# A change to a kernel

A Trainium2 kernel in raw Bass. Each change is traced through the code before it is run; then its result is given, and at the end why.

## The kernel

This version passes the check below. Parts that the changes do not touch are left out, as marked.

~~~python
import concourse.bass as bass
from concourse import mybir
from contextlib import ExitStack
F32 = mybir.dt.float32
F32R = mybir.dt.float32r
I32 = mybir.dt.int32
ALU = mybir.AluOpType
ACT = mybir.ActivationFunctionType
AX = mybir.AxisListType
P = 128
LQ = 256
QT = LQ // P
DM = 512
MC = DM // P
LK = 4096
NDCA = 16
KDIM = 256
KC = KDIM // P
H = 16
HD = 32
G = 4
NG = H // G
NB = 8
TB = LK // P // NB
# ... lines 25 to 27 left out
SCALE = float(HD) ** -0.5
def two_part(t):
    return t.bitcast(F32)
class Pools:
# ... lines 32 to 38 left out
    def sb(self, name, shape, dt=F32):
        return self.ctx.enter_context(self.nc.sbuf_tensor(name, shape, dt))
    def ps(self, name, shape):
        return self.ctx.enter_context(self.nc.psum_tensor(name, shape, F32))
    def sem(self, name):
        self.sems.append(self.nc.alloc_semaphore(name))
        return self.sems[-1]
    def chain(self, eng, name):
        sem, count = self.sem(name), [0]
        def link(ins):
            count[0] += 1
            ins.then_inc(sem, 1)
            eng.wait_ge(sem, count[0])
        return link
def bc(ap, axis, n):
    ap = ap.unsqueeze(axis)
# ... lines 55 to 64 stand in the diff
        aggr = p.sb("x_aggr", [P, QT, 2])
        xr = p.sb("x_rstd", [P, QT])
        mhalf = p.sb("minus_half", [P, 32])
        cin = p.sb("ctx_in", [P, NB, TB, KDIM])
        wkv = p.sb("w_kv", [P, KC, 2 * DM])
        wsp = p.sb("w_kv_parts", [P, 2, KC, 2 * DM], F32R)
# ... lines 71 to 77 stand in the diff
        qb = p.sb("qn_b", [P, HD])
        dw = p.sb("kn_dca_w", [NDCA, HD])
        db = p.sb("kn_dca_b", [NDCA, HD])
        mean = p.sb("w_mean", [P, MC * H])
        q = p.sb("q", [P, QT * H, HD])
        qsq = p.sb("q_sq", [P, QT * H, HD])
        qv = p.sb("q_var", [P, QT * H])
        qs = p.sb("q_stack", [P, QT, H, 3 * HD], F32R)
        spare = cin[:].rearrange("p b t c -> p (b t c)")
        qall = spare[0:3 * HD, 0:H * LQ].rearrange("p (h l) -> p h l", h=H).bitcast(F32R)
# ... lines 88 to 93 stand in the diff
        kdv = p.sb("k_dca_var", [NDCA, H])
        kdb = p.sb("k_dca_blocks", [P, NG, G * NDCA])
        sd = p.sb("s_dca", [P, QT * H, NDCA])
        sm = p.sb("s_dca_max", [P, QT * H])
        ssum = p.sb("s_dca_sum", [P, QT * H])
        mkd = p.sb("mask_k_dca", [P, G, NDCA])
        mvd = p.sb("mask_v_dca", [G * NDCA, G, HD])
        rep = p.sb("repeat_dca", [NDCA, G, NDCA])
# ... lines 102 to 116 stand in the diff
        block = ctx.enter_context(nc.Block())
# ... lines 118 to 143 stand in the diff
            act.dma_start(qb[:], io["L0_xattn_qn_b"].partition_broadcast(P)).then_inc(par_in, 16)
            act.dma_start(dw[:], io["L0_xattn_kn_dca_w"].partition_broadcast(NDCA)).then_inc(par_in, 16)
            act.dma_start(db[:], io["L0_xattn_kn_dca_b"].partition_broadcast(NDCA)).then_inc(par_in, 16)
            for h in range(G):
# ... lines 148 to 163 stand in the diff
                               ACT.Copy).then_inc(qst_ready, 1)
            for i in range(2):
                act.wait_ge(qT_ps, i + 1)
                act.activation(qT[:, 2 * i:2 * i + 2, :], psb[i][:].rearrange("p (c l) -> p c l", c=2), ACT.Copy).then_inc(qT_ready, 1)
# ... lines 168 to 170 left out
        def _(pool):
            link = p.chain(pool, "pool_chain")
            link(pool.memset(keep.ident[:], 0.0))
            link(pool.affine_select(out=keep.ident[:], in_=keep.ident[:], compare_op=ALU.not_equal, fill=1.0, base=0,
                                    pattern=[[-1, P]], channel_multiplier=1))
            pool.memset(mhalf[:], -0.5).then_inc(mask_done, 1)
            pool.wait_ge(mask_done, 1)
            pool.wait_ge(var_ready, 1)
            pool.tensor_tensor(xr[:], xr[:], mhalf[:, 0:QT], ALU.pow).then_inc(rstd_ready, 1)
# ... lines 180 to 196 left out
            pool.memset(keep.eps[:], 0.0).then_inc(mask_done, 1)
            pool.wait_ge(var_ready, 2)
            pool.tensor_tensor(qv[:], qv[:], mhalf[:, 0:QT * H], ALU.pow).then_inc(rstd_ready, 1)
            pool.wait_ge(var_ready, 3)
            pool.tensor_tensor(kdv[:], kdv[:], mhalf[0:NDCA, 0:H], ALU.pow).then_inc(rstd_ready, 1)
# ... lines 202 to 212 stand in the diff
                link(dve.bn_aggr(aggr[:, t, :], stat[:, t, :]))
            dve.tensor_scalar(xr[:], aggr[:, :, 1], 1e-5, None, ALU.add).then_inc(var_ready, 1)
            def low(b):
# ... lines 216 to 277 stand in the diff
            dve.wait_ge(mask_done, 2)
            dve.wait_ge(kdT_ps, 1)
            for g in range(NG):
                dve.tensor_tensor(kdb[:, g, :].rearrange("p (h k) -> p h k", h=G),
                                  bc(psa[0][:, g * NDCA:(g + 1) * NDCA], 1, G), mkd[:], ALU.mult).then_inc(blocks_ready, 1)
            dve.wait_ge(vrep_ps, 1)
            for g in range(NG):
                dve.tensor_tensor(vdb[:, g, :], psa[1][0:G * NDCA, g * P:(g + 1) * P],
                                  mvd[:].rearrange("p h d -> p (h d)"), ALU.mult).then_inc(blocks_ready, 1)
            dve.wait_ge(sd_ps, 1)
            s3 = psa[0][:].rearrange("p (h k) -> p h k", k=NDCA)
            link(dve.tensor_reduce(sm[:], s3, AX.X, ALU.max))
            dve.tensor_tensor(sd[:], s3, bc(sm[:], 2, NDCA), ALU.subtract).then_inc(sdm_ready, 1)
            dve.wait_ge(sde_ready, 1)
            link(dve.tensor_reduce(ssum[:], sd[:], AX.X, ALU.add))
            link(dve.reciprocal(ssum[:], ssum[:]))
            dve.tensor_tensor(sd[:], sd[:], bc(ssum[:], 2, NDCA), ALU.mult).then_inc(pd_ready, 1)
            for i in range(2):
                dve.wait_ge(pdT_ps, i + 1)
                dve.tensor_copy(pdT[:, 2 * i:2 * i + 2, :], psb[i][0:G * NDCA, :].rearrange("p (c l) -> p c l", c=2)).then_inc(pdT_ready, 1)
            for i in range(2):
                dve.wait_ge(cd_ps, i + 1)
                dve.tensor_copy(dcaT[:, 2 * i:2 * i + 2, :], psa[i][:].rearrange("p (c l) -> p c l", c=2)).then_inc(keep.dca_done, 1)
# ... lines 301 to 307 stand in the diff
                for t in range(TB):
# ... lines 309 to 314 stand in the diff
                    last = pe.transpose(psa[c // 2][:, (c % 2) * LQ + t * P:(c % 2) * LQ + (t + 1) * P],
# ... lines 316 to 331 stand in the diff
                    pe.wait_ge(qst_ready, b - 1)
                for hh in range(2):
                    for t in range(QT):
                        last = pe.transpose(psa[b % 2][0:3 * HD, hh * LQ + t * P:hh * LQ + (t + 1) * P],
                                            two_part(qs[:, t, 2 * b + hh, :]), keep.ident[:])
                last.then_inc(qst_ps, 1)
            pe.wait_ge(kdc_ready, 1)
            for g in range(NG):
                for t in range(QT):
                    src = q[:, t * H + g * G:t * H + (g + 1) * G, :].rearrange("p h d -> p (h d)")
                    last = pe.transpose(psb[g // 2][:, (g % 2) * LQ + t * P:(g % 2) * LQ + (t + 1) * P], src, keep.ident[:])
                if g % 2:
                    last.then_inc(qT_ps, 1)
            pe.wait_ge(kd_ready, 1)
            pe.wait_ge(mask_done, 2)
            pe.wait_ge(qst_ready, NB)
# ... lines 348 to 350 left out
            pe.matmul(psa[1][0:G * NDCA, :], rep[:].rearrange("p h k -> p (h k)"), kd[:, DM:], start=True, stop=True).then_inc(vrep_ps, 1)
            pe.wait_ge(blocks_ready, 2 * NG)
            pe.wait_ge(qT_ready, 2)
            for t in range(QT):
                for g in range(NG):
                    at = (t * NG + g) * G * NDCA
# ... lines 357 to 359 left out
            for g in range(NG):
                for t in range(QT):
                    src = sd[:, t * H + g * G:t * H + (g + 1) * G, :].rearrange("p h k -> p (h k)")
                    last = pe.transpose(psb[g // 2][0:G * NDCA, (g % 2) * LQ + t * P:(g % 2) * LQ + (t + 1) * P], src, keep.ident[:])
# ... lines 364 to 366 left out
            for g in range(NG):
                last = pe.matmul(psa[g // 2][:, (g % 2) * LQ:(g % 2 + 1) * LQ], vdb[:, g, :], pdT[:, g, :], start=True, stop=True)
                if g % 2:
                    last.then_inc(cd_ps, 1)
# ... lines 371 to 384 stand in the diff
        kv = p.sb("k_var", [P, NB, TB * G])
        kn = keep.x1[:, 0, :].rearrange("p (t n) -> p t n", t=TB)
        ktf = keep.x1[:, 1, :]
        PR = 4
        pr = p.sb("probs", [P, PR, 2, LQ])
        prs = p.sb("probs_pair_sum", [P, 2, 2 * LQ])
        mx = p.sb("row_max", [P, QT, NB])
# ... lines 392 to 395 left out
        mhalf = p.sb("minus_half2", [P, TB * G])
        epst = p.sb("k_eps", [P, TB * G])
        ones = p.sb("ones_hd", [P, HD])
        ps_e = [p.ps(f"ps_e{i}", [P, 2 * LQ]) for i in range(2)]
        ps_m = [p.ps(f"ps_m{i}", [P, BK]) for i in range(2)]
        ps_o = [p.ps(f"ps_o{i}", [P, 2 * LQ]) for i in range(2)]
        ps_kv = p.ps("ps_kv", [P, BK])
# ... lines 403 to 421 stand in the diff
        def keys_in(b):
            return min(BK, KEYS - b * BK)
        def tile_keys(t):
            return min(P, KEYS - t * P)
# ... lines 426 to 428 left out
        at = lambda k, lag: (k - lag) // 2 if k is not None and k >= lag and (k - lag) % 2 == 0 and (k - lag) // 2 < NB else None
        SQ, RED, POW, NORM, TURN, HIGH, LOW = 2,3,4,8,9,10,11
        TURNS = 2 * NB + LOW
# ... lines 432 to 435 left out
        def stack_high(sp, h, c):
            ks = slice(c * 2 * BK, (c + 1) * 2 * BK)
            hr = slice(h * HD, (h + 1) * HD)
            for row in (0, 2 * HD):
                sp.dma_start(two_part(kst[h % 2][row:row + HD, ks]), two_part(kth[hr, ks])).then_inc(kst_in[h % 2][c], 16)
        def stack_low(sp, h, c):
            ks = slice(c * 2 * BK, (c + 1) * 2 * BK)
            hr = slice(h * HD, (h + 1) * HD)
            sp.dma_start(two_part(kst[h % 2][HD:2 * HD, ks]), two_part(ktl[hr, ks])).then_inc(kst_in[h % 2][c], 16)
        def stack(sp, h, c):
            stack_high(sp, h, c)
            stack_low(sp, h, c)
# ... lines 448 to 472 stand in the diff
                        stack_high(sp, 0, c)
# ... lines 474 to 489 stand in the diff
                stack(sp, 1, c)
                sp.wait_ge(s["v_evac"], 4 * (c + 1))
                copy_v(c)
            group(0, True)
            with sp.Fori(1, NG - 1) as g:
                group(g, True)
# ... lines 496 to 503 stand in the diff
                pool.wait_ge(s["kss_ready"], gp * NB + b + 1)
                pool.tensor_tensor(kv[:, b, :], kv[:, b, :], epst[:], ALU.add).then_inc(s["kvar_ready"], 1)
                pool.wait_ge(s["kvar_ready"], gp * NB + b + 1)
                pool.tensor_tensor(kv[:, b, :], kv[:, b, :], mhalf[:], ALU.pow).then_inc(s["krstd_ready"], 1)
            def group(g, more):
                for h in range(G):
                    n = g * G + h
                    for u in range(UN):
                        k = turn_in(h, u)
                        if more and at(k, POW) is not None:
                            rstd(g + 1, at(k, POW))
                        if u % 2 and u < UN - 1:
                            pair = u // 2
                            pool.wait_ge(s["p_ready"], n * UN + u + 1)
                            wait(pool, "sum_ready", n * 4 + pair // 2)
                            pool.tensor_tensor(prs[:, pair % 2, :], pr[:, (u - 1) % PR].rearrange("p t l -> p (t l)"),
# ... lines 520 to 525 stand in the diff
            group(NG - 1, False)
        @block.scalar
        def _(act):
            def values(gp, hv, first):
                act.wait_ge(s["kv_evac"], gp * HV + hv + 1)
# ... lines 531 to 533 left out
                act.activation(vnew[:, 2 * hv:2 * hv + 2, :].rearrange("p t (h d) -> p t h d", d=HD), src[:, :, :, HD:], ACT.Copy).then_inc(s["v_evac"], 1)
            def square(gp, b):
                act.wait_ge(s["kv_evac"], gp * HV + 2 * b + 2)
                wait(act, "kss_ready", gp * NB + b)
                act.activation(ksq[:], kc[:, b % KR], ACT.Square, scale=HD ** -0.5).then_inc(s["ksq_ready"], 1)
            def high(gp, b, first):
                bank = KTB[first][b % len(KTB[first])]
                act.wait_ge(s["kt_ps"], gp * NB + b + 1)
                wait(act, "ktlo_ready", gp * NB + b)
                if not first and b % 2 == 0:
                    act.wait_ge(kst_in[1][b // 2], gp * 96)
                act.activation(ktf, bank[:], ACT.Identity, bias=keep.knb[:], scale=keep.knw[:]).then_inc(s["ktf_ready"], 1)
                act.activation(kth[:, b * BK:(b + 1) * BK], bank[:], ACT.Identity, bias=keep.knb[:], scale=keep.knw[:]).then_inc(s["kthi_ready"], 1)
            def out_parts(n, h):
# ... lines 548 to 550 left out
                act.activation(o[:], ps_o[h % 2][:], ACT.Copy).then_inc(s["o_ready"], 1)
            def head_out(g, n, h):
# ... lines 553 to 555 left out
                rows = slice(h * HD, (h + 1) * HD)
                act.activation(og[rows].rearrange("p t l -> p (t l)"), ps_o[h % 2][rows, :], ACT.Copy).then_inc(s["og_ready"], 1)
            def group(g, more):
                for h in range(G):
                    n = g * G + h
                    before = isinstance(n, int) and n == 0
                    for u in range(UN):
# ... lines 563 to 577 left out
                        if more and k is not None and k < HV:
                            values(g + 1, k, False)
                        if more and at(k, SQ) is not None:
                            square(g + 1, at(k, SQ))
# ... lines 582 to 588 stand in the diff
                if at(k, SQ) is not None:
                    square(0, at(k, SQ))
                if at(k, HIGH) is not None:
                    high(0, at(k, HIGH), True)
            group(0, True)
            with act.Fori(1, NG - 1) as g:
                group(g, True)
            group(NG - 1, False)
            out_parts(NG * G - 1, G - 1)
            head_out(NG - 1, NG * G - 1, G - 1)
        @block.vector
        def _(dve):
            def evacuate(gp, hv, first):
                dve.wait_ge(s["kv_ps"], gp * HV + hv + 1)
                src = KVB[first][hv % len(KVB[first])][:].rearrange("p (t h e) -> p t h e", t=2, e=2 * HD)
                bias = bc(bg[:].rearrange("p (h e) -> p h e", e=2 * HD), 1, 2)
                if hv % 2 == 0 and not (first and hv // 2 < KR):
                    dve.wait_ge(s["kn_ready"], gp * NB + hv // 2 - KR + 1)
                half = slice(hv % 2 * 2 * G, (hv % 2 + 1) * 2 * G)
                dve.tensor_tensor(kc[:, hv // 2 % KR, half, :].rearrange("p (t h) d -> p t h d", t=2), src[:, :, :, 0:HD],
                                  bias[:, :, :, 0:HD], ALU.add).then_inc(s["kv_evac"], 1)
            def reduce(gp, b):
                dve.wait_ge(s["ksq_ready"], gp * NB + b + 1)
                dve.tensor_reduce(kv[:, b, :], ksq[:], AX.X, ALU.add).then_inc(s["kss_ready"], 1)
            def norm(gp, b):
                dve.wait_ge(s["krstd_ready"], gp * NB + b + 1)
                wait(dve, "kt_ps", gp * NB + b)
                dve.tensor_tensor(kn.rearrange("p t (h d) -> p (t h) d", d=HD), kc[:, b % KR], bc(kv[:, b, :], 2, HD), ALU.mult).then_inc(s["kn_ready"], 1)
            def low(gp, b, first):
                dve.wait_ge(s["kthi_ready"], gp * NB + b + 1)
                if not first and b % 2 == 0:
                    dve.wait_ge(kst_in[1][b // 2], gp * 96)
                ks = slice(b * BK, (b + 1) * BK)
                dve.tensor_tensor(ktl[:, ks], ktf, two_part(kth[:, ks]), ALU.subtract).then_inc(s["ktlo_ready"], 1)
# ... lines 623 to 635 left out
            def minus_max(n):
# ... lines 637 to 641 left out
                dve.tensor_tensor(mp[:, :, 1], nm[:], two_part(mp[:, :, 0]), ALU.subtract).then_inc(s["mp_ready"], 1)
            def max_rows(n, h):
                dve.wait_ge(s["mt_ps"], n + 1)
                dve.tensor_copy(qg[3 * HD:, h, :], ps_m[0][0:2, 0:LQ]).then_inc(s["qm_ready"], 1)
            def normalise(g):
# ... lines 647 to 653 left out
                dve.tensor_tensor(keep.ctxT[:, bass.ts(g, LQ)], og[:, 0, :], og[:, 1, :], ALU.mult).then_inc(s["cx_ready"], 1)
                yield
            def group(g, more):
                for h in range(G):
                    n = g * G + h
                    for u in range(UN):
# ... lines 660 to 670 left out
                            for m in max_units(u, 1):
                                row_max(n + 1, m)
                        if h == 0 and u == 7:
# ... lines 674 to 680 stand in the diff
            for u in range(MXU):
                row_max(0, u)
            minus_max(0)
            max_rows(0, 0)
            group(0, True)
            with dve.Fori(1, NG - 1) as g:
                group(g, True)
            group(NG - 1, False)
            for _ in normalise(NG - 1):
                pass
        @block.tensor
        def _(pe):
            def project(gp, hv, first):
                if hv == 0:
                    pe.wait_ge(s["wg_in"], gp * 32 + 32)
                bank = KVB[first][hv % len(KVB[first])]
                wait(pe, "v_evac", gp * HV + hv + 1 - len(KVB[first]))
# ... lines 698 to 702 left out
                last.then_inc(s["kv_ps"], 1)
            def turn(gp, b, first):
                bank = KTB[first][b % len(KTB[first])]
                pe.wait_ge(s["kn_ready"], gp * NB + b + 1)
                wait(pe, "kthi_ready", gp * NB + b + 1 - len(KTB[first]))
                for t in range(TB):
                    last = pe.transpose(bank[:, t * P:(t + 1) * P], kn[:, t, :], keep.ident[:])
                last.then_inc(s["kt_ps"], 1)
            def max_unit(g, h, n, u):
                kb, t = divmod(u, QT)
                m = keys_in(kb)
                if u == 0:
                    pe.wait_ge(q_in[h], g * 16 + 16)
# ... lines 716 to 754 left out
            def fold(n, h):
                pe.wait_ge(s["o_ready"], n + 1)
                rows = slice(h * HD, (h + 1) * HD)
                pe.matmul(ps_o[h % 2][rows, :], keep.fold[:], o[:], start=True, stop=True).then_inc(s["f_ready"], 1)
# ... lines 759 to 786 left out
                        for m in max_units(u, 1) if ahead else ():
                            unit_of(m)
            def finish(g, n, h):
# ... lines 790 to 796 stand in the diff
                if at(k, TURN) is not None:
                    turn(0, at(k, TURN), True)
            for u in range(MXU):
# ... lines 800 to 805 stand in the diff
            group(NG - 1, False)
            finish(NG - 1, NG * G - 1, G - 1)
            fold(NG * G - 1, G - 1)
def project_attention(nc, io, keep, d_scr):
    with ExitStack() as ctx:
# ... lines 811 to 814 left out
        c = p.sb("ctx_sum", [P, NG * LQ])
        dca = p.sb("dca_again", [P, NG * LQ])
        ps = [p.ps(f"ps_wo{t}", [P, DM]) for t in range(QT)]
        dca_in = p.sem("dca_in")
        wo_in, xb_in, xb_ready, c_ready, wo_ps = (p.sem(n) for n in ("wo_in", "xb_in", "xb_ready", "c_ready", "wo_ps"))
        block = ctx.enter_context(nc.Block())
        @block.sync
        def _(sp):
            sp.dma_start(dca[:], d_scr).then_inc(dca_in, 16)
            sp.dma_start(wo[:], io["L0_xattn_Wo"].rearrange("(c p) n -> p c n", p=P)).then_inc(wo_in, 16)
            sp.dma_start(bo[:], io["L0_xattn_bo"].partition_broadcast(P)).then_inc(xb_in, 16)
            sp.dma_start(x[:], io["x"].rearrange("o (t p) d -> p (o t) d", p=P)).then_inc(xb_in, 16)
        @block.vector
        def _(dve):
            dve.wait_ge(dca_in, 16)
            dve.tensor_tensor(c[:], keep.ctxT[:], dca[:], ALU.add).then_inc(c_ready, 1)
            dve.wait_ge(xb_in, 32)
            dve.tensor_tensor(x[:], x[:], bc(bo[:], 1, QT), ALU.add).then_inc(xb_ready, 1)
            dve.wait_ge(xb_ready, 1)
            for t in range(QT):
                dve.wait_ge(wo_ps, t + 1)
                dve.tensor_tensor(keep.x1[:, t, :], ps[t][:], x[:, t, :], ALU.add).then_inc(keep.x1_ready, 1)
# ... lines 837 to 849 left out
CT = DI // P
XT = (DI + 2 * NS) // P
# ... lines 852 to 862 left out
def load_expert(sp, io, keep, g, j):
    full = (FT - 1) * P
    for n, w, t in (("g", io["L0_ffn_gate_proj_w"], keep.wg[j]), ("u", io["L0_ffn_up_proj_w"], keep.wu[j])):
        sp.dma_start(t[:, 0:FT - 1, :], w[bass.ds(g, 1), 0:full, :].rearrange("o (i p) d -> p (o i) d", p=P)).then_inc(keep.w_in[n, j], 16)
        sp.dma_start(t[0:FI - full, FT - 1, :], w[bass.ds(g, 1), full:, :].rearrange("o p d -> p (o d)")).then_inc(keep.w_in[n, j], 16)
    sp.dma_start(keep.wd[j][:], io["L0_ffn_down_proj_w"][bass.ds(g, 1), :, :].rearrange("o (c p) i -> p (o c) i", p=P)).then_inc(keep.w_in["d", j], 16)
def mixer_projections(nc, io, keep):
    with ExitStack() as ctx:
        p = Pools(nc, ctx)
        stat = p.sb("u_stat", [P, QT, 6])
        aggr = p.sb("u_aggr", [P, QT, 2])
        ur = p.sb("u_rstd", [P, QT])
        un = p.sb("u", [P, QT, DM])
        mhalf = p.sb("minus_half3", [P, QT])
# ... lines 877 to 899 left out
        s = {n: p.sem("m_" + n) for n in names.split()}
        w_in = [p.sem(f"w_rows_in{i}") for i in range(2)]
# ... lines 902 to 905 left out
        def _(sp):
            sp.dma_start(wdt[:], wv[(CT + XT) * P:, :]).then_inc(s["wd_in"], 16)
            rows = wv[0:(CT + XT) * P, :].rearrange("(i j p) d -> i j p d", j=2, p=P)
            for j in range(2):
                sp.dma_start(w[:, j, :], rows[NZ, j]).then_inc(w_in[j], 16)
            sp.dma_start(cw[:], io["L0_attn_conv_w"].rearrange("(c p) k -> p c k", p=P)).then_inc(s["conv_in"], 16)
            sp.dma_start(cb[:], io["L0_attn_conv_b"].rearrange("(c p) -> p c", p=P), allow_slow_non_contiguous=True).then_inc(s["conv_in"], 16)
            sp.dma_start(dtb[:], io["L0_attn_dt_bias"].partition_broadcast(P)).then_inc(keep.mix_par_in, 16)
# ... lines 914 to 918 left out
            def load_w(i, row):
                for j in range(2):
                    sp.wait_ge(s["wT_ps"], 2 * i + j - 1)
                    sp.dma_start(w[:, j, :], rows[row, j]).then_inc(w_in[j], 16)
# ... lines 923 to 980 left out
        def _(dve):
# ... lines 982 to 1000 left out
            def conv(i):
                for k in range(TAPS):
                    for j in range(2):
# ... lines 1004 to 1006 left out
                        if k == 0:
# ... lines 1008 to 1010 left out
                            ins = dve.tensor_scalar(cv[:, j, 0, :], src, taps[:, 0:1], cb[:, bass.ts(m, 1)], ALU.mult, ALU.add)
                        else:
                            dve.wait_ge(s["conv_ready"], (i * TAPS + k - 1) * 2 + j + 1)
                            ins = dve.scalar_tensor_tensor(cv[:, j, k, :], src, taps[:, k:k + 1], cv[:, j, k - 1, :], ALU.mult, ALU.add)
# ... lines 1015 to 1091 left out
def mixer(nc, io, keep):
    with ExitStack() as ctx:
# ... lines 1094 to 1107 left out
        mhalf = p.sb("minus_half4", [P, QT])
# ... lines 1109 to 1272 left out
def route(nc, io, keep):
    with ExitStack() as ctx:
        p = Pools(nc, ctx)
        stat = p.sb("h_stat", [P, QT, 6])
        aggr = p.sb("h_aggr", [P, QT, 2])
        hr = p.sb("h_rstd", [P, QT])
        hn = p.sb("h_norm", [P, QT, DM])
        mhalf = p.sb("minus_half5", [P, QT])
# ... lines 1281 to 1291 left out
        sm = p.sb("router_sum", [P, QT])
# ... lines 1293 to 1451 left out
INNER = [min(P, FI - i * P) for i in range(FT)]
# ... lines 1453 to 1491 left out
def experts(nc, io, keep):
    with ExitStack() as ctx:
# ... lines 1494 to 1509 left out
        rows = INNER
# ... lines 1511 to 1535 left out
        def _(dve):
# ... lines 1537 to 1543 left out
            def turn(g, j, more):
# ... lines 1545 to 1547 left out
                for i in range(FT):
                    r = rows[i]
                    dve.wait_ge(s["sg_ready"], g * FT + i + 1)
                    dve.tensor_tensor(ac[0:r, i, :], sg[0:r, i, :], ps_gu[(j * FT + i) % 2][0:r, LQ:], ALU.mult).then_inc(s["ac_ready"], 1)
# ... lines 1552 to 1554 left out
                    dve.tensor_tensor(al[0:r, i, :], ac[0:r, i, :], two_part(ah[0:r, i, :]), ALU.subtract).then_inc(s["al_ready"], 1)
# ... lines 1556 to 1561 left out
                for t in range(QT):
                    dve.wait_ge(s["y_ps"], g * QT + t + 1)
                    weight = keep.scal[:, bass.ds(g + t * FG, 1)]
                    dve.scalar_tensor_tensor(keep.x1[:, t, :], ps_y[t][:], weight, keep.x1[:, t, :], ALU.mult, ALU.add).then_inc(s["y_read"], 1)
# ... lines 1566 to 1623 left out
def declare_experts(f, keep):
    two = lambda name, shape: [f.sb(f"{name}{i}", shape, F32R) for i in range(2)]
    keep.gh, keep.gl = two("gate_T_hi", [P, MC, FI]), two("gate_T_lo", [P, MC, FI])
    keep.uh, keep.ul = two("up_T_hi", [P, MC, FI]), two("up_T_lo", [P, MC, FI])
    keep.dh, keep.dl = two("down_T_hi", [P, FT, DM]), two("down_T_lo", [P, FT, DM])
    keep.ps_t = [f.ps(f"ps_wt_{i}", [P, DM]) for i in range(2)]
    keep.wt_ps, keep.wt_hi, keep.wt_lo = f.sem("f_wt_ps"), f.sem("f_wt_hi"), f.sem("f_wt_lo")
    keep.hT = f.sb("h_T", [P, MC, LQ])
    keep.muT = f.sb("mask_up_T", [P, DM])
    keep.softz = f.sb("group_softmax_rows", [P, FG * LQ])
    keep.scal = f.sb("group_weight", [P, QT * FG])
    keep.muT_ready, keep.scal_ready, keep.softz_ready = f.sem("muT_ready"), f.sem("scal_ready"), f.sem("softz_ready")
def build_program(nc, io, out):
    with ExitStack() as ctx:
        p = Pools(nc, ctx)
        keep = Keep()
        keep.ident = p.sb("ident", [P, P])
        keep.x1 = p.sb("x1", [P, QT, DM])
        keep.x1_ready, keep.kn_in, keep.dca_done = p.sem("x1_ready"), p.sem("kn_in"), p.sem("dca_done")
        keep.x2_ready = p.sem("x2_ready")
        q_scr = nc.dram_tensor("q_scratch", [3 * HD, H, LQ], F32).ap()
        w_scr = nc.dram_tensor("w_scratch", [P, 2, KC, 2 * DM], F32).ap()
        b_scr = nc.dram_tensor("b_scratch", [P, 2 * DM], F32).ap()
        d_scr = nc.dram_tensor("dca_scratch", [P, NG * LQ], F32).ap()
        with ExitStack() as actx:
# ... lines 1649 to 1652 left out
            keep.knb = a.sb("kn_b", [P, 1])
            keep.ctxT = a.sb("attn_T", [P, NG * LQ])
            with ExitStack() as cctx:
# ... lines 1656 to 1661 stand in the diff
        with ExitStack() as fctx:
            f = Pools(nc, fctx)
            two = lambda name, shape: [f.sb(f"{name}{i}", shape) for i in range(2)]
            keep.wg, keep.wu, keep.wd = two("gate_rows_", [P, FT, DM]), two("up_rows_", [P, FT, DM]), two("down_rows_", [P, MC, FI])
            keep.w_in = {(n, j): f.sem(f"{n}_in{j}") for n in "gud" for j in range(2)}
            with ExitStack() as mctx:
# ... lines 1668 to 1674 left out
                keep.ones = m.sb("ones", [P, P])
# ... lines 1676 to 1678 left out
                keep.mix_par_in, keep.wo_in, keep.dAU_ready = m.sem("mix_par_in"), m.sem("w_out_in"), m.sem("dAU_ready")
# ... lines 1680 to 1684 left out
        with ExitStack() as ectx:
            done = Pools(nc, ectx).sem("done")
            block = ectx.enter_context(nc.Block())
            @block.sync
            def _(sp):
                sp.dma_start(out.rearrange("o (t p) d -> p (o t) d", p=P), keep.x1[:]).then_inc(done, 16)
                sp.wait_ge(done, 16)
# ... lines 1692 to 1701 left out
    io = {n: nc.dram_tensor(n, a.shape, mybir.dt.from_np(a.dtype), kind="ExternalInput").ap() for n, a in arrays.items()}
# ... lines 1703 to 1706 left out
~~~

## The check

Each version is built for the chip and then run in the instruction-level simulator with its race detector on. The run must end, and the outputs must be finite and agree with the reference within bounds. A version can fail by a data race, a semaphore race, a deadlock, NaN or inf, wrong values, a read of memory that it has not written, or a refusal by the build. The simulator fills memory that was never written with NaN and refuses most reads of bytes that still belong to an earlier tile. The race detector takes semaphore waits and drains, with what follows from them, as order. Queue order serves between TensorE's matmuls and transposes, except in the row-tile case below; on another engine it does not order a compute instruction's write after an earlier compute instruction's read, whatever the distance. It also counts as data races, when nothing orders them, two engines on one PSUM bank and 32-partition quadrant, reads included; two matmuls from different row tiles of one tiling mode into one bank and quadrant; and two Pool instructions in which different Q7 cores both read or both write the same 16 partitions, the cores being counted from each operand's start partition. A wait on an engine's compute instruction covers its earlier compute instructions. Most reads of SBUF or PSUM bytes last written under another tensor's name are refused, padding included.

## Change 1, to the kernel above

~~~diff
--- before.py
+++ after.py
@@ -55,10 +55,16 @@
     shape = list(ap.shape)
     shape[axis] = n
     return ap.to_broadcast(shape)
+def load_group_weights(sp, keep, w_scr, b_scr, g):
+    sp.dma_start(two_part(keep.wg[:]), w_scr[:, :, :, bass.ts(g, 2 * P)]).then_inc(keep.wg_in, 16)
+    sp.dma_start(keep.bg[:], b_scr[:, bass.ts(g, 2 * P)]).then_inc(keep.wg_in, 16)
+def load_head_queries(sp, keep, q_scr, g, h):
+    sp.dma_start(two_part(keep.qg[0:3 * HD, h, :]), q_scr[:, bass.ds(g * G + h, 1), :].rearrange("p h l -> p (h l)")).then_inc(keep.q_in[h], 16)
 def prepare_attention(nc, io, keep, q_scr, w_scr, b_scr, d_scr):
     with ExitStack() as ctx:
         p = Pools(nc, ctx)
-        x = p.sb("x_in", [P, QT, DM])
+        x = keep.x1
+        dcaT = keep.ctxT[:].rearrange("p (g l) -> p g l", g=NG)
         xn = p.sb("x_norm", [P, QT, DM])
         xT = p.sb("x_norm_T", [P, MC, LQ])
         stat = p.sb("x_stat", [P, QT, 6])
@@ -71,7 +77,6 @@
         wq = p.sb("w_q", [P, MC, DM])
         bq = p.sb("b_q", [P, DM])
         bkv = p.sb("b_kv", [P, 2 * DM])
-        dcaT = p.sb("dca_T", [P, NG, LQ])
         wd = p.sb("w_dca", [P, KC, 2 * DM])
         bd = p.sb("b_dca", [NDCA, 2 * DM])
         qw = p.sb("qn_w", [P, HD])
@@ -88,6 +93,7 @@
         pdT = spare[0:G * NDCA, H * LQ:(H + 4) * LQ].rearrange("p (g l) -> p g l", g=NG)
         qT = spare[:, (H + 4) * LQ:(H + 8) * LQ].rearrange("p (g l) -> p g l", g=NG)
         vdb = spare[0:G * NDCA, (H + 8) * LQ:(H + 10) * LQ].rearrange("p (g n) -> p g n", g=NG)
+        yd = p.sb("y_dca", [NDCA, KDIM])
         ydT = p.sb("y_dca_T", [P, KC, NDCA])
         kd = p.sb("kv_dca", [NDCA, 2 * DM])
         kdsq = p.sb("k_dca_sq", [NDCA, H, HD])
@@ -102,15 +108,15 @@
         psc = [p.ps(f"ps_ctx{i}", [P, KC, BK]) for i in range(2)]
         psa = [p.ps(f"ps_a{i}", [P, DM]) for i in range(2)]
         psb = [p.ps(f"ps_b{i}", [P, DM]) for i in range(2)]
-        x_in, mask_done, pool_aux = p.sem("x_in_"), p.sem("masks_done"), p.sem("pool_aux")
+        x_in, yd_in, mask_done = p.sem("x_in_"), p.sem("yd_in"), p.sem("masks_done")
         ctx_in = [p.sem(f"ctx_in{b}") for b in range(NB)]
         wkv_in, wq_in, wd_in, par_in = p.sem("wkv_in"), p.sem("wq_in"), p.sem("wd_in"), p.sem("par_in")
         cT_ready, chi_ready, clo_ready = p.sem("cT_ready"), p.sem("chi_ready"), p.sem("clo_ready")
         var_ready, rstd_ready = p.sem("var_ready"), p.sem("rstd_ready")
-        xn_ready, xT_ps, xT_ready = p.sem("xn_ready"), p.sem("xT_ps"), p.sem("xT_ready")
-        wq_ready, q_ps, qc_ready, qsq_ready = p.sem("wq_ready"), p.sem("q_ps"), p.sem("qc_ready"), p.sem("qsq_ready")
-        q_ready, qst_ps, qst_ready, qT_ps, qT_ready = (p.sem(n) for n in ("q_ready", "qst_ps", "qst_ready", "qT_ps", "qT_ready"))
-        wsp_ready, scr_out = p.sem("wsp_ready"), p.sem("scr_out")
+        xn_ready, qh_ready, xT_ps, xT_ready = p.sem("xn_ready"), p.sem("qh_ready"), p.sem("xT_ps"), p.sem("xT_ready")
+        wq_ready, wkc_ready, wsh_ready, wd_ready, ydT_ps, q_ps, qc_ready, qsq_ready = p.sem("wq_ready"), p.sem("wkc_ready"), p.sem("wsh_ready"), p.sem("wd_ready"), p.sem("ydT_ps"), p.sem("q_ps"), p.sem("qc_ready"), p.sem("qsq_ready")
+        qn_ready, q_ready, qst_ps, qst_ready, qT_ps, qT_ready = (p.sem(n) for n in ("qn_ready", "q_ready", "qst_ps", "qst_ready", "qT_ps", "qT_ready"))
+        wsp_ready, scr_out, q_out, d_out = p.sem("wsp_ready"), p.sem("scr_out"), p.sem("q_out"), p.sem("d_out")
         yd_ready, kd_ps, kdc_ready, kdsq_ready, kd_ready = (p.sem(n) for n in ("yd_ready", "kd_ps", "kdc_ready", "kdsq_ready", "kd_ready"))
         kdT_ps, vrep_ps, blocks_ready, sd_ps, sdm_ready, sde_ready = (p.sem(n) for n in ("kdT_ps", "vrep_ps", "blocks_ready", "sd_ps", "sdm_ready", "sde_ready"))
         pd_ready, pdT_ps, pdT_ready, cd_ps = (p.sem(n) for n in ("pd_ready", "pdT_ps", "pdT_ready", "cd_ps"))
@@ -118,26 +124,32 @@
         @block.sync
         def _(sp):
             sp.dma_start(x[:], io["x"].rearrange("o (t p) d -> p (o t) d", p=P)).then_inc(x_in, 16)
+            sp.dma_start(wq[:], io["L0_xattn_Wq"].rearrange("(c p) n -> p c n", p=P)).then_inc(wq_in, 16)
+            sp.dma_start(bq[:], io["L0_xattn_bq"].partition_broadcast(P)).then_inc(wq_in, 16)
             for b in range(NB):
                 src = io["ctx_1024"][0, b * BK:(b + 1) * BK, :].rearrange("(t p) c -> p t c", p=P)
                 sp.dma_start(cin[:, b], src).then_inc(ctx_in[b], 16)
             sp.wait_ge(wsp_ready, 1)
             sp.dma_start(w_scr, two_part(wsp[:])).then_inc(scr_out, 16)
+            sp.dma_start(b_scr, bkv[:]).then_inc(scr_out, 16)
+            sp.wait_ge(scr_out, 32)
+            load_group_weights(sp, keep, w_scr, b_scr, 0)
             sp.wait_ge(qst_ready, NB)
-            sp.dma_start(q_scr, two_part(qall)).then_inc(scr_out, 16)
-            sp.dma_start(b_scr, bkv[:]).then_inc(scr_out, 16)
+            sp.dma_start(q_scr, two_part(qall)).then_inc(q_out, 16)
+            sp.wait_ge(q_out, 16)
+            for h in range(G):
+                load_head_queries(sp, keep, q_scr, 0, h)
             sp.wait_ge(keep.dca_done, 2)
-            sp.dma_start(d_scr, dcaT[:].rearrange("p g l -> p (g l)")).then_inc(scr_out, 16)
-            sp.wait_ge(scr_out, 64)
+            sp.dma_start(d_scr, keep.ctxT[:]).then_inc(d_out, 16)
+            sp.wait_ge(d_out, 16)
         @block.scalar
         def _(act):
             w3 = lambda a: a.rearrange("(c p) n -> p c n", p=P)
+            act.dma_start(yd[:], io["ctx_1024"][0, LK - NDCA:, :]).then_inc(yd_in, 16)
             act.dma_start(wkv[:, :, 0:DM], w3(io["L0_xattn_Wk"])).then_inc(wkv_in, 16)
             act.dma_start(wkv[:, :, DM:], w3(io["L0_xattn_Wv"])).then_inc(wkv_in, 16)
             act.dma_start(bkv[:, 0:DM], io["L0_xattn_bk"].partition_broadcast(P)).then_inc(wkv_in, 16)
             act.dma_start(bkv[:, DM:], io["L0_xattn_bv"].partition_broadcast(P)).then_inc(wkv_in, 16)
-            act.dma_start(wq[:], w3(io["L0_xattn_Wq"])).then_inc(wq_in, 16)
-            act.dma_start(bq[:], io["L0_xattn_bq"].partition_broadcast(P)).then_inc(wq_in, 16)
             act.dma_start(wd[:], w3(io["L0_xattn_Wkv_dca"])).then_inc(wd_in, 16)
             act.dma_start(bd[:], io["L0_xattn_bkv_dca"].partition_broadcast(NDCA)).then_inc(wd_in, 16)
             act.dma_start(qw[:], io["L0_xattn_qn_w"].partition_broadcast(P)).then_inc(par_in, 16)
@@ -148,16 +160,31 @@
                 rows = slice(h * HD, (h + 1) * HD)
                 act.dma_start(keep.knw[rows, :], io["L0_xattn_kn_w"].unsqueeze(1)).then_inc(keep.kn_in, 16)
                 act.dma_start(keep.knb[rows, :], io["L0_xattn_kn_b"].unsqueeze(1)).then_inc(keep.kn_in, 16)
-            for b in range(NB):
+            def high(b):
                 act.wait_ge(cT_ready, b + 1)
                 act.activation(keep.cTh[:, :, b * BK:(b + 1) * BK], psc[b % 2][:], ACT.Copy).then_inc(chi_ready, 1)
+            act.wait_ge(ydT_ps, 1)
+            act.activation(ydT[:], psb[0][:, 0:KC * NDCA].rearrange("p (c k) -> p c k", c=KC), ACT.Copy).then_inc(yd_ready, 1)
+            high(0)
+            high(1)
             for i in range(2):
                 act.wait_ge(xT_ps, i + 1)
                 act.activation(xT[:, 2 * i:2 * i + 2, :], psa[i][:].rearrange("p (c l) -> p c l", c=2), ACT.Copy).then_inc(xT_ready, 1)
+            high(2)
+            act.wait_ge(wkc_ready, 1)
+            act.activation(wsp[:, 0], wkv[:], ACT.Copy).then_inc(wsh_ready, 1)
+            high(3)
             act.wait_ge(qc_ready, 1)
             act.activation(qsq[:], q[:], ACT.Square).then_inc(qsq_ready, 1)
+            high(4)
+            high(5)
             act.wait_ge(kdc_ready, 1)
             act.activation(kdsq[:], kd[:, 0:DM].rearrange("p (h d) -> p h d", d=HD), ACT.Square).then_inc(kdsq_ready, 1)
+            high(6)
+            high(7)
+            act.wait_ge(qn_ready, 1)
+            for i in range(2):
+                act.activation(qs[:].rearrange("p t h e -> p (t h) e")[:, :, i * HD:(i + 1) * HD], q[:], ACT.Copy).then_inc(qh_ready, 1)
             for b in range(NB):
                 act.wait_ge(qst_ps, b + 1)
                 act.activation(qall[:, 2 * b:2 * b + 2, :], psa[b % 2][0:3 * HD, :].rearrange("p (h l) -> p h l", h=2),
@@ -202,11 +229,16 @@
         @block.vector
         def _(dve):
             link = p.chain(dve, "dve_chain")
-            def centre(w, groups):
+            def centre(w, groups, done=None):
                 n = w.shape[0]
                 link(dve.tensor_reduce(mean[0:n, 0:groups], w, AX.X, ALU.add))
                 link(dve.tensor_scalar(mean[0:n, 0:groups], mean[0:n, 0:groups], 1.0 / HD, None, ALU.mult))
-                link(dve.tensor_tensor(w, w, bc(mean[0:n, 0:groups], 2, HD), ALU.subtract))
+                ins = dve.tensor_tensor(w, w, bc(mean[0:n, 0:groups], 2, HD), ALU.subtract)
+                if done is None:
+                    link(ins)
+                else:
+                    ins.then_inc(done, 1)
+                    dve.wait_ge(done, 1)
             dve.wait_ge(x_in, 16)
             for t in range(QT):
                 link(dve.bn_stats(stat[:, t, :], x[:, t, :]))
@@ -216,62 +248,59 @@
                 dve.wait_ge(chi_ready, b + 1)
                 part = slice(b * BK, (b + 1) * BK)
                 dve.tensor_tensor(keep.cTl[:, :, part], psc[b % 2][:], two_part(keep.cTh[:, :, part]), ALU.subtract).then_inc(clo_ready, 1)
+            heads = lambda w: w.rearrange("p (h d) -> p h d", d=HD)
+            dve.wait_ge(rstd_ready, 1)
+            for t in range(QT):
+                dve.tensor_scalar(xn[:, t, :], x[:, t, :], aggr[:, t, 0:1], xr[:, t:t + 1], ALU.subtract, ALU.mult).then_inc(xn_ready, 1)
+            dve.wait_ge(wq_in, 32)
+            centre(wq[:].rearrange("p c (h d) -> p (c h) d", d=HD), MC * H)
+            centre(heads(bq[:]), H, wq_ready)
             low(0)
             low(1)
-            dve.wait_ge(rstd_ready, 1)
-            for t in range(QT):
-                dve.tensor_scalar(xn[:, t, :], x[:, t, :], aggr[:, t, 0:1], xr[:, t:t + 1], ALU.subtract, ALU.mult).then_inc(xn_ready, 1)
-            low(2)
-            low(3)
-            dve.wait_ge(wq_in, 32)
-            centre(wq[:].rearrange("p c (h d) -> p (c h) d", d=HD), MC * H)
-            centre(bq[:].rearrange("p (h d) -> p h d", d=HD), H)
-            low(4)
-            low(5)
             dve.wait_ge(wkv_in, 64)
             centre(wkv[:].rearrange("p c (h e) -> p (c h) e", e=2 * HD)[:, :, 0:HD], KC * H)
-            centre(bkv[:].rearrange("p (h e) -> p h e", e=2 * HD)[:, :, 0:HD], H)
-            low(6)
-            low(7)
-            link(dve.tensor_copy(wsp[:, 0], wkv[:]))
+            centre(bkv[:].rearrange("p (h e) -> p h e", e=2 * HD)[:, :, 0:HD], H, wkc_ready)
+            low(2)
+            dve.wait_ge(wsh_ready, 1)
             dve.tensor_tensor(wsp[:, 1], wkv[:], two_part(wsp[:, 0]), ALU.subtract).then_inc(wsp_ready, 1)
-            tail = slice(LK - NDCA, LK)
-            dve.wait_ge(clo_ready, NB)
-            link(dve.tensor_tensor(ydT[:], two_part(keep.cTh[:, :, tail]), two_part(keep.cTl[:, :, tail]), ALU.add))
             dve.wait_ge(wd_in, 32)
-            kpart = wd[:, :, 0:DM]
             for c in range(KC):
-                centre(kpart[:, c].rearrange("p (h d) -> p h d", d=HD), H)
-            centre(bd[:, 0:DM].rearrange("p (h d) -> p h d", d=HD), H)
-            vb = bd[:, DM:].rearrange("p (h d) -> p h d", d=HD)
-            link(dve.tensor_tensor(vb, vb, bkv[0:NDCA, :].rearrange("p (h e) -> p h e", e=2 * HD)[:, :, HD:], ALU.add))
-            dve.tensor_copy(sm[0:1, 0:1], mean[0:1, 0:1]).then_inc(yd_ready, 1)
+                centre(heads(wd[:, c, 0:DM]), H)
+            centre(heads(bd[:, 0:DM]), H)
+            vb = heads(bd[:, DM:])
+            dve.tensor_tensor(vb, vb, bkv[0:NDCA, :].rearrange("p (h e) -> p h e", e=2 * HD)[:, :, HD:], ALU.add).then_inc(wd_ready, 1)
+            dve.wait_ge(wd_ready, 1)
+            low(3)
             for t in range(QT):
                 dve.wait_ge(q_ps, t + 1)
                 ins = dve.tensor_tensor(q[:, t * H:(t + 1) * H, :].rearrange("p h d -> p (h d)"), psa[t][:], bq[:], ALU.add)
                 link(ins) if t + 1 < QT else ins.then_inc(qc_ready, 1)
-            dve.wait_ge(par_in, 64)
+            low(4)
             dve.wait_ge(qsq_ready, 1)
             link(dve.tensor_reduce(qv[:], qsq[:], AX.X, ALU.add))
             dve.tensor_scalar(qv[:], qv[:], 1.0 / HD, 1e-6, ALU.mult, ALU.add).then_inc(var_ready, 1)
-            dve.wait_ge(rstd_ready, 2)
-            link(dve.tensor_tensor(q[:], q[:], bc(qv[:], 2, HD), ALU.mult))
-            link(dve.tensor_tensor(q[:], q[:], bc(qw[:], 1, QT * H), ALU.mult))
-            link(dve.tensor_tensor(q[:], q[:], bc(qb[:], 1, QT * H), ALU.add))
-            link(dve.tensor_scalar(q[:], q[:], SCALE, None, ALU.mult))
-            qs3 = qs[:].rearrange("p t h e -> p (t h) e")
-            link(dve.tensor_copy(qs3[:, :, 0:HD], q[:]))
-            link(dve.tensor_copy(qs3[:, :, HD:2 * HD], q[:]))
-            dve.tensor_tensor(qs3[:, :, 2 * HD:], q[:], two_part(qs3[:, :, 0:HD]), ALU.subtract).then_inc(q_ready, 1)
+            low(5)
             for i in range(2):
                 dve.wait_ge(kd_ps, i + 1)
                 ins = dve.tensor_tensor(kd[:, i * DM:(i + 1) * DM], psb[i][0:NDCA, :], bd[:, i * DM:(i + 1) * DM], ALU.add)
                 link(ins) if i == 0 else ins.then_inc(kdc_ready, 1)
+            low(6)
             dve.wait_ge(kdsq_ready, 1)
             link(dve.tensor_reduce(kdv[:], kdsq[:], AX.X, ALU.add))
             dve.tensor_scalar(kdv[:], kdv[:], 1.0 / HD, 1e-6, ALU.mult, ALU.add).then_inc(var_ready, 1)
+            dve.wait_ge(par_in, 64)
+            link(dve.tensor_scalar(qw[:], qw[:], SCALE, None, ALU.mult))
+            link(dve.tensor_scalar(qb[:], qb[:], SCALE, None, ALU.mult))
+            low(7)
+            dve.wait_ge(rstd_ready, 2)
+            link(dve.tensor_tensor(q[:], q[:], bc(qv[:], 2, HD), ALU.mult))
+            link(dve.tensor_tensor(q[:], q[:], bc(qw[:], 1, QT * H), ALU.mult))
+            dve.tensor_tensor(q[:], q[:], bc(qb[:], 1, QT * H), ALU.add).then_inc(qn_ready, 1)
+            qs3 = qs[:].rearrange("p t h e -> p (t h) e")
+            dve.wait_ge(qh_ready, 1)
+            dve.tensor_tensor(qs3[:, :, 2 * HD:], q[:], two_part(qs3[:, :, 0:HD]), ALU.subtract).then_inc(q_ready, 1)
             dve.wait_ge(rstd_ready, 3)
-            k3 = kd[:, 0:DM].rearrange("p (h d) -> p h d", d=HD)
+            k3 = heads(kd[:, 0:DM])
             link(dve.tensor_tensor(k3, k3, bc(kdv[:], 2, HD), ALU.mult))
             link(dve.tensor_tensor(k3, k3, bc(dw[:], 1, H), ALU.mult))
             dve.tensor_tensor(k3, k3, bc(db[:], 1, H), ALU.add).then_inc(kd_ready, 1)
@@ -301,7 +330,7 @@
         @block.tensor
         def _(pe):
             pe.wait_ge(mask_done, 1)
-            for b in range(NB):
+            def turn_context(b):
                 pe.wait_ge(ctx_in[b], 16)
                 if b >= 2:
                     pe.wait_ge(clo_ready, b - 1)
@@ -309,6 +338,12 @@
                     for c in range(KC):
                         last = pe.transpose(psc[b % 2][:, c, t * P:(t + 1) * P], cin[:, b, t, c * P:(c + 1) * P], keep.ident[:])
                 last.then_inc(cT_ready, 1)
+            pe.wait_ge(yd_in, 16)
+            for c in range(KC):
+                last = pe.transpose(psb[0][:, c * NDCA:(c + 1) * NDCA], yd[:, c * P:(c + 1) * P], keep.ident[0:NDCA, 0:NDCA])
+            last.then_inc(ydT_ps, 1)
+            turn_context(0)
+            turn_context(1)
             pe.wait_ge(xn_ready, QT)
             for c in range(MC):
                 for t in range(QT):
@@ -316,16 +351,22 @@
                                         xn[:, t, c * P:(c + 1) * P], keep.ident[:])
                 if c % 2:
                     last.then_inc(xT_ps, 1)
+            turn_context(2)
             pe.wait_ge(xT_ready, 2)
-            pe.wait_ge(yd_ready, 1)
+            pe.wait_ge(wq_ready, 1)
             for t in range(QT):
                 for c in range(MC):
                     last = pe.matmul(psa[t][:], xT[:, c, t * P:(t + 1) * P], wq[:, c, :], start=c == 0, stop=c == MC - 1)
                 last.then_inc(q_ps, 1)
+            turn_context(3)
+            pe.wait_ge(yd_ready, 1)
+            pe.wait_ge(wd_ready, 1)
             for i in range(2):
                 for c in range(KC):
                     last = pe.matmul(psb[i][0:NDCA, :], ydT[:, c, :], wd[:, c, i * DM:(i + 1) * DM], start=c == 0, stop=c == KC - 1)
                 last.then_inc(kd_ps, 1)
+            for b in range(4, NB):
+                turn_context(b)
             pe.wait_ge(q_ready, 1)
             for b in range(NB):
                 if b >= 2:
@@ -371,14 +412,12 @@
 def attend(nc, io, keep, q_scr, w_scr, b_scr):
     with ExitStack() as ctx:
         p = Pools(nc, ctx)
-        wg = p.sb("w_group", [P, 2, KC, G * 2 * HD], F32R)
-        bg = p.sb("b_group", [P, G * 2 * HD])
+        wg, bg, qg, q_in = keep.wg, keep.bg, keep.qg, keep.q_in
         kth = p.sb("k_T_hi", [P, LK], F32R)
         ktl = p.sb("k_T_lo", [P, LK], F32R)
         vnew = p.sb("v_new", [P, LK // P, P])
         v = p.sb("v", [P, LK // P, P])
         kst = [p.sb(f"k_stack{i}", [3 * HD + 2, LK], F32R) for i in range(2)]
-        qg = p.sb("q_group", [3 * HD + 2, G, LQ], F32R)
         KR = 4
         kc = p.sb("k_centred", [P, KR, TB * G, HD])
         ksq = p.sb("k_sq", [P, TB * G, HD])
@@ -403,19 +442,18 @@
         ps_kt = p.ps("ps_kt", [P, BK])
         KVB = {True: [ps_kv, ps_o[0]], False: [ps_kv]}
         KTB = {True: [ps_kt, ps_o[1]], False: [ps_kt]}
-        names = ("wg_in consts kv_ps kv_evac v_evac ksq_ready kss_ready kvar_ready krstd_ready kn_ready kt_ps kthi_ready "
+        names = ("consts rows kv_ps kv_evac v_evac ksq_ready kss_ready kvar_ready krstd_ready kn_ready kt_ps kthi_ready "
                  "ktf_ready ktlo_ready ms_ready mx_ready nm_ready mp_hi mp_ready mt_ps qm_ready es_ready p_ready pv_ready "
                  "pair_ready sum_ready o_ready f_ready og_ready rden_ready cx_ready")
         s = {n: p.sem(n) for n in names.split()}
+        s["wg_in"] = keep.wg_in
         kst_in = [[p.sem(f"kst_in{i}_{c}") for c in range(NB // 2)] for i in range(2)]
         v_in = [p.sem(f"v_in{c}") for c in range(NB // 2)]
-        q_in = [p.sem(f"q_in{h}") for h in range(G)]
         block = ctx.enter_context(nc.Block())
         UN = LK // P // 2
         MXU = QT * NB
         HV = 2 * NB
         NC4 = NB // 2
-        NCONST = 6
         def wait(eng, name, value):
             if not (isinstance(value, int) and value <= 0):
                 eng.wait_ge(s[name], value)
@@ -448,25 +486,20 @@
         @block.sync
         def _(sp):
             tiles = LK // P // NC4
-            def load_w(g):
-                sp.dma_start(two_part(wg[:]), w_scr[:, :, :, bass.ts(g, 2 * P)]).then_inc(s["wg_in"], 16)
-                sp.dma_start(bg[:], b_scr[:, bass.ts(g, 2 * P)]).then_inc(s["wg_in"], 16)
             def copy_v(c):
                 part = slice(c * tiles, (c + 1) * tiles)
                 sp.dma_start(v[:, part, :], vnew[:, part, :]).then_inc(v_in[c], 16)
-            def load_q(g, h):
-                sp.dma_start(two_part(qg[0:3 * HD, h, :]), q_scr[:, bass.ds(g * G + h, 1), :].rearrange("p h l -> p (h l)")).then_inc(q_in[h], 16)
             def group(g, more):
                 es = g * G * UN
                 if more:
                     sp.wait_ge(s["kv_ps"], (g + 1) * HV)
-                    load_w(g + 1)
+                    load_group_weights(sp, keep, w_scr, b_scr, g + 1)
                 for h in (2, 3):
                     for c in range(NC4):
                         sp.wait_ge(s["es_ready"], es + (h - 2) * UN + 4 * (c + 1))
                         stack(sp, h, c)
                     if more:
-                        load_q(g + 1, h - 2)
+                        load_head_queries(sp, keep, q_scr, g + 1, h - 2)
                 if more:
                     for c in range(NC4):
                         sp.wait_ge(s["kthi_ready"], (g + 1) * NB + 2 * (c + 1))
@@ -474,16 +507,13 @@
                         sp.wait_ge(s["ktlo_ready"], (g + 1) * NB + 2 * (c + 1))
                         stack_low(sp, 0, c)
                     sp.wait_ge(s["es_ready"], es + 3 * UN)
-                    load_q(g + 1, 2)
+                    load_head_queries(sp, keep, q_scr, g + 1, 2)
                     for c in range(NC4):
                         sp.wait_ge(s["pv_ready"], es + 3 * UN + 4 * (c + 1))
                         copy_v(c)
                         stack(sp, 1, c)
                     sp.wait_ge(s["es_ready"], es + 4 * UN)
-                    load_q(g + 1, 3)
-            load_w(0)
-            for h in range(G):
-                load_q(0, h)
+                    load_head_queries(sp, keep, q_scr, g + 1, 3)
             for c in range(NC4):
                 sp.wait_ge(s["ktlo_ready"], 2 * (c + 1))
                 stack(sp, 0, c)
@@ -496,8 +526,7 @@
             group(NG - 1, False)
         @block.gpsimd
         def _(pool):
-            for n, (t, value) in enumerate(((ones[:], 1.0), (two_part(kst[0][3 * HD:, :]), 1.0), (two_part(kst[1][3 * HD:, :]), 1.0),
-                                            (epst[:], 1e-6), (mhalf[:], -0.5), (o[:], 0.0))):
+            for n, (t, value) in enumerate(((ones[:], 1.0), (epst[:], 1e-6), (mhalf[:], -0.5))):
                 pool.memset(t, value).then_inc(s["consts"], 1)
                 pool.wait_ge(s["consts"], n + 1)
             def rstd(gp, b):
@@ -520,6 +549,9 @@
                                                pr[:, u % PR].rearrange("p t l -> p (t l)"), ALU.add).then_inc(s["pair_ready"], 1)
             for b in range(NB):
                 rstd(0, b)
+            for i in range(2):
+                pool.memset(two_part(kst[i][3 * HD:, :]), 1.0).then_inc(s["rows"], 1)
+                pool.wait_ge(s["rows"], i + 1)
             group(0, True)
             with pool.Fori(1, NG - 1) as g:
                 group(g, True)
@@ -582,7 +614,6 @@
                         if more and at(k, HIGH) is not None:
                             high(g + 1, at(k, HIGH), False)
             act.wait_ge(keep.kn_in, 16 * 2 * G)
-            act.wait_ge(s["consts"], NCONST)
             for k in range(TURNS):
                 if k < HV:
                     values(0, k, True)
@@ -674,7 +705,6 @@
                             steps = iter(()) if isinstance(g, int) and g == 0 else normalise(g - 1)
                         if h == 0 and u >= 7:
                             next(steps, None)
-            dve.wait_ge(s["consts"], NCONST)
             dve.wait_ge(s["wg_in"], 32)
             for k in range(TURNS):
                 project(0, k, True)
@@ -790,7 +820,6 @@
                 weighted(g, n, h, UN - 2)
                 weighted(g, n, h, UN - 1)
                 sums(n, h, 3)
-            pe.wait_ge(s["consts"], NCONST)
             for k in range(TURNS):
                 if k < HV:
                     project(0, k, True)
@@ -800,6 +829,8 @@
                 max_unit(0, 0, 0, u)
             turn_max(0)
             pe.wait_ge(s["kthi_ready"], NB)
+            pe.wait_ge(s["consts"], 3)
+            pe.wait_ge(s["rows"], 2)
             group(0, True)
             with pe.Fori(1, NG - 1) as g:
                 group(g, True)
@@ -1656,6 +1687,10 @@
                 c = Pools(nc, cctx)
                 keep.cTh = c.sb("ctx_T_hi", [P, KC, LK], F32R)
                 keep.cTl = c.sb("ctx_T_lo", [P, KC, LK], F32R)
+                keep.wg = c.sb("w_group", [P, 2, KC, G * 2 * HD], F32R)
+                keep.bg = c.sb("b_group", [P, G * 2 * HD])
+                keep.qg = c.sb("q_group", [3 * HD + 2, G, LQ], F32R)
+                keep.wg_in, keep.q_in = c.sem("wg_in"), [c.sem(f"q_in{h}") for h in range(G)]
                 prepare_attention(nc, io, keep, q_scr, w_scr, b_scr, d_scr)
                 attend(nc, io, keep, q_scr, w_scr, b_scr)
             project_attention(nc, io, keep, d_scr)
~~~

### Trace

1. Hunks in order.
- New helpers `load_group_weights` and `load_head_queries`. `x` becomes `keep.x1`, `dcaT` becomes a view of `keep.ctxT`.
- `dca_T` is dropped, and `yd` [16,256] is added.
- Semaphores: `pool_aux` goes; `yd_in`, `qh_ready`, `wkc_ready`, `wsh_ready`, `wd_ready`, `ydT_ps`, `qn_ready`, `q_out`, `d_out` come.
- SP: `wq`/`bq` loads move here, and the group 0 weights and queries are loaded in the prepare phase.
- ACT: `ydT` copy, `high(b)` interleaved with other work, `wsp[:, 0]` and two `qs` copies taken from DVE.
- DVE: `centre(..., done)`, `low(b)` reordered, SCALE folded into `qw`/`qb`.
- PE: `turn_context(b)` interleaved, `yd` transposes into `psb[0]`.
- `attend`: buffers come from `keep`, constants shrink to three plus `rows`, the `NCONST` waits go, PE waits `consts` 3 and `rows` 2.
- `build_program`: `wg`, `bg`, `qg` and their semaphores move to `cctx`.

2. Space in the prepare phase, in bytes per partition. The outer tensors `ident`, `x1`, `ctxT`, `knw`, `knb` are 8712. `cTh`+`cTl` are 65536. `wg` 4096, `bg` 1024, `qg` 4096. Then `xn`, `xT` 8192; small statistics and `mhalf` 200; `cin` 32768; `wkv` 8192; `wsp` 16384; `wq` 8192; `bq` 2048; `bkv` 4096; `wd` 8192; `bd` 4096; four parameter rows 512; `mean` 256; `q`, `qsq` 8192; `qv` 128; `qs` 12288; `yd`, `ydT` 1152; `kd` 4096; `kdsq` 2048; `kdv`, `kdb` 1088; `sd`, `sm`, `ssum` 2304; masks 1024. The sum is 208912 against about 212800. Lines 1649 to 1652 are left out and hold a few small tensors (`fold`, `eps` likely). The margin is about 3,900, so a refusal is not indicated.

3. Do the shared names break a read? `x1` is loaded by SP and DVE waits `x_in` 16; only DVE reads it. `attend` writes it later, in another block. `ctxT` is filled by the two `dcaT` copies; SP waits `keep.dca_done` 2, stores it and waits `d_out` 16 before the phase ends. `normalise` then overwrites it. No stale bytes appear.

4. The `yd` path. ACT loads `yd`; PE waits `yd_in` 16 and `mask_done` 1 (which follows `ident` on Pool). Two transposes of [16,128] with `ident[0:16,0:16]` give [128,16] at columns 0 and 16 of `psb[0]`. ACT waits `ydT_ps` 1 and copies 32 columns. PE rewrites `psb[0]` for `kd` only after `pe.wait_ge(yd_ready, 1)`, so the bank is handed over.

5. Deadlock across PE, ACT and DVE? DVE reaches `wq_ready` with only inputs and `rstd_ready` 1. `low(0)`, `low(1)` need `high(0)`, `high(1)`, whose PE transposes carry no `clo_ready` wait. PE block 2 needs `clo_ready` 1; ACT reaches `high(2)` after the `xT` copies. `high(3)` follows `wsh_ready`, which needs `wkc_ready`, issued on DVE before `low(2)`. PE block 3 needs `clo_ready` 2 and follows the `q` matmuls. `low(4)` needs `high(4)`, behind `qsq`, behind `qc_ready`, already issued. PE block 4 follows the `kd` matmuls, which need `wd_ready`, issued before `low(3)`. `low(6)` needs `high(6)`, behind `kdsq`, behind `kdc_ready`, issued just before it. Block 7 needs `clo_ready` 6. No cycle.

6. Are the `psc` and `psa` banks reused safely? Block b waits `clo_ready` b-1, so `low(b-2)` has read the bank, itself after `high(b-2)`. `psa` goes from `xT` to `q` through `xT_ready` 2, and from `q` to the stacked transposes through the DVE adds that precede `q_ready`. Both hold.

7. The `qs` tensor, now with three writers' pieces. ACT waits `qn_ready` 1 and issues, for i = 0 and 1, `act.activation(qs[...][:, :, i * HD:(i + 1) * HD], q[:], ACT.Copy).then_inc(qh_ready, 1)`. Copy 0 fills columns 0:32 and raises `qh_ready` to 1; copy 1 fills 32:64 and raises it to 2.
DVE runs `dve.wait_ge(qh_ready, 1)`, reads columns 0:32, writes columns 64:96 and raises `q_ready`. For that subtraction alone, 1 is enough.
PE runs `pe.wait_ge(q_ready, 1)` and, for b = 0, transposes `two_part(qs[:, t, 2 * b + hh, :])`, all 96 columns of heads 0 and 1.

8. What orders copy 1 before that PE read? `q_ready` carries only what DVE had seen, namely `qh_ready` at 1, which covers copy 0 and what ACT did earlier. Copy 1 is later on ACT's queue. No printed line waits for `qh_ready` 2. In the PE loop, b = 0 and b = 1 have no `qst_ready` wait. From b = 2 the wait on `qst_ready` b-1 names an ACT instruction issued after copy 1, so those trips are covered. Trips 0 and 1, heads 0 to 3, are not.
Could duration close it? Copy 1 covers 1024 elements, about 0.85 µs by the Trainium skill's ScalarE page at one element per cycle; DVE's subtraction of 1024 fp32 elements takes a little over 1 µs. The data will probably have landed, so values may well be right. Still, the architecture page states that engines run in parallel and synchronise only through semaphores, so duration is no order. Before the change both copies were DVE instructions chained ahead of `q_ready`. The write of `qs` columns 32:64 by ACT and the read by PE are unordered.

9. The DRAM round trip. SP waits `wsp_ready` 1, which follows the `bkv` centring on DVE, stores both, waits `scr_out` 32, then loads `wg` and `bg`, giving `wg_in` 32. PE and DVE wait for 32. `q_scr` is stored after `qst_ready` 8, waited at `q_out` 16, then reloaded per head, giving `q_in[h]` 16. Later groups expect g*16+16. Counts agree.

10. Constants in `attend`. `ones`, `epst`, `mhalf` raise `consts` to 3, and Pool waits after each. The `kst` rows 96:98 are set under `rows`, and PE waits 2 before `group(0)`. The `max_unit` operands before that wait are in lines left out. `o` loses its memset, but `act.activation(o[:], ps_o[h % 2][:], ACT.Copy)` writes all of it before `fold`, which waits `o_ready`.

11. Weighing: the missing order in step 8 exists on every schedule, since no wait links copy 1 to the PE transposes of trips 0 and 1. It sits in the first phase, ahead of anything in `attend`. Space and deadlock both close. The forecast is a data race on `qs` between ScalarE's second copy and TensorE's transposes.

Verdict before the run: it fails with a data race (chance of passing: 4 in 100).

### Result

The version failed with a data race.

~~~text
RaceCondition: Single-core race (core 0)
READ(q_stack) without proper synchronization with prior op WRITE(q_stack) which is Activation instruction #35, but this READ is only synchronized with Activation instructions through #34.
Prior Instruction I-130 : ACT Activation out=[dt.float32r@q_stack_set+32:[[3072, 128], [96, 32], [1, 32]]] in=[dt.float32@q_set:[[1024, 128], [1, 1024]], 0, 1, 0] func=ActivationFunctionType.Copy  update:S[qh_ready]++1
Current Instruction I-462 :  PE Matmult wait:S[q_ready]>=1 out=[dt.float32@ps_a0_set:[[512, 96], [1, 128]]] in=[dt.float32@ident_set:[[128, 128], [1, 128]], dt.float32@q_stack_set:[[3072, 128], [1, 96]]] start_tensor_calc=True stop_tensor_calc=True is_transpose=True tile_size=(128, 128) tile_position=(0, 0) 
~~~

## Trying a fix

Steps 7 and 8 found it: I-130 is ScalarE's second `qs` copy (`q_stack` offset +32, Activation #35), and I-462 is TensorE's first stack transpose. `q_ready` vouches only through #34. DVE must wait for both copies before raising `q_ready`.

~~~diff
--- before.py
+++ after.py
@@ -298,5 +298,5 @@
             dve.tensor_tensor(q[:], q[:], bc(qb[:], 1, QT * H), ALU.add).then_inc(qn_ready, 1)
             qs3 = qs[:].rearrange("p t h e -> p (t h) e")
-            dve.wait_ge(qh_ready, 1)
+            dve.wait_ge(qh_ready, 2)
             dve.tensor_tensor(qs3[:, :, 2 * HD:], q[:], two_part(qs3[:, :, 0:HD]), ALU.subtract).then_inc(q_ready, 1)
             dve.wait_ge(rstd_ready, 3)
~~~

With the wait at 2, both copies come before the subtraction, so `q_ready` orders them before every transpose. `qh_ready` gets exactly two increments, and both copies need only `qn_ready`, which DVE raises earlier, so no deadlock arises. Space is unchanged. The remaining risk is a later fault that this race hid, most likely in `attend`, where the constants were regrouped; the printed waits there appear sufficient. Chance of passing: 89 in 100.

The patched version failed with a data race.

~~~text
RaceCondition: Serialization hazard (Pool instruction with Q7 core 6 writing SBUF partitions 96-111 then Pool instruction with Q7 core 0 writing SBUF partitions 96-111): the earlier instruction is Pool instruction #44 and engine Pool is only synchronized with Pool instructions through #43 when the current instruction issues; two Q7 cores both reading, or both writing, the same 16 SBUF partitions at the same time can corrupt data and hang the Pool engine (seen on trn2 hardware). Make the Pool engine wait for the earlier instruction's completion before it issues the current one.
Earlier instruction:
I-921 :  PL TensorTensor wait:S[kvar_ready]>=8 out=[dt.float32@k_var_set+112:[[128, 128], [1, 16]]] in=[dt.float32@k_var_set+112:[[128, 128], [1, 16]], dt.float32@minus_half2_set:[[16, 128], [1, 16]]] op=AluOpType.pow  update:S[krstd_ready]++1
Current instruction:
[cut]
~~~

### A second try, on top of the first

The message no longer names `q_stack`: the first fault is gone and another, which it hid, shows. I-921, Pool instruction #44, is the `pow` of `rstd(0, 7)`: `k_var_set+112` is block 7, and it raises `krstd_ready` to 8. Its core 6 writes partitions 96-111. The current instruction is cut, but core 0 writing from partition 96 matches the `kst` memset, whose operand starts at `3 * HD` = 96. Change 1 moved these memsets behind the `rstd` loop. The last Pool wait there is `kvar_ready` 8, which covers only #43, the add. A repair must make Pool wait for `krstd_ready` at `NB` before the first memset. The other printed places hold: `rows` and `consts` are waited after each memset. Placing the wait once before the loop keeps the late row fill.

~~~diff
--- before.py
+++ after.py
@@ -550,4 +550,5 @@
             for b in range(NB):
                 rstd(0, b)
+            pool.wait_ge(s["krstd_ready"], NB)
             for i in range(2):
                 pool.memset(two_part(kst[i][3 * HD:, :]), 1.0).then_inc(s["rows"], 1)
~~~

`krstd_ready` reaches 8 exactly when the eighth `pow` completes, so the wait covers #44 and all earlier Pool work before core 0 writes partition 96. Pool itself raises that count with instructions issued ahead of the wait, so no new deadlock can arise, and later increments are issued after the wait. The two memsets share a core map, and `rows` 2 precedes `group(0, True)`. What remains is a fault later in `attend`, in lines partly left out. Chance of passing: 88 in 100.

The patched version passed the check.

The patched version passed in the simulator and was not run on a chip. Both faults are cured. The `krstd_ready` wait was not tested alone. The current instruction of the second message is cut: that it is the first `kst` memset is inferred from its core and partitions, and the pass with only that wait added bears it out. `qh_ready` 2 gives up the overlap of the second copy with DVE's subtraction. "DVE must wait" is too strong: PE could wait. So is "must make Pool wait": filling the rows before `rstd` also serves. "covers only #43" should read through #43. "appear sufficient" was false.

## Why change 1 failed

The deciding rule comes from the check: a wait on an engine's compute instruction covers it and its earlier compute instructions, not a later one on the same queue. In the passing kernel both copies were DVE instructions, `link(dve.tensor_copy(...))`, each waited for before the subtraction that raised `q_ready`.

The second fault falls under the check's rule on Pool: two instructions in which different Q7 cores both write the same 16 partitions need a wait that covers the earlier one, or an explicit drain, between them, the cores being counted from each operand's start partition. Before the change the `kst` memsets came ahead of the `rstd` loop, each waited for under `consts`.

A chip has the first gap too: the Trainium skill's architecture page says engines synchronise only through semaphores and calls unsynchronised access to the same memory a real hazard. Whether stale columns would actually be read depends on timing. The hazard of two Q7 cores on the same partitions is also real on trn2.

The trace in hindsight. Steps 7 and 8 decided the first fault and hold. Step 10 missed one order: it checked that Pool waits after each memset, but not what precedes the first `kst` memset, the last `pow` into `kv`. The first race hid this until it was mended, so the forecast of a data race was right but named one of two.

Recounted: the space sum is 208912 with about 3,900 to spare before the small tensors of lines 1649 to 1652, and block 7 does wait for `clo_ready` 6. The reported program ran up to the race, so the build did not refuse it. The patched version keeps these allocations and this interleaving, and its pass settles the doubts about space and deadlock for the simulator.

Step 2 guessed at the tensors in lines 1649 to 1652, and step 10 left the `max_unit` operands open. The duration estimate in step 8 remains untested.

To carry over. When copies move to another engine and one semaphore counts them, check each reader of the result against the count of the last piece it reads. An intermediate engine that waits for the first piece passes on no order for the second. When Pool work is moved, check too that a wait that covers the earlier of the two, or an explicit drain, separates it from each Pool instruction, in front or behind, in which a different Q7 core reads the 16 partitions that it reads or writes the 16 that it writes, the cores being counted from each operand's start partition.
